# A change to a kernel

A Trainium2 kernel in Tile for eight cores. Each change is traced through the code before it is run; then its result is given, and at the end why.

## The inputs

From the reference program:

~~~python
kernel_name = 'mk_prb_d1_jaxref_r4_57c1df'
_drawn_inputs = setup_float32
def setup_float32(seed: int=0):
    np.random.seed(seed)
    _w = jnp.asarray
    def _L0_attn_setup():
        import jax, jax.numpy as jnp
        import numpy as np
        HEADS = 16
        DIM_HEAD = 64
        B, T, C = (4, 512, 256)
        def apply_rope(x):
            d = x.shape[-1]
            seq_len = x.shape[1]
            inv_freq = 1.0 / 10000.0 ** (jnp.arange(0, d, 2, dtype=jnp.float32) / d)
            pos = jnp.arange(seq_len, dtype=jnp.float32)
            ang = pos[:, None] * inv_freq[None, :]
            sin = jnp.sin(ang)[None]
            cos = jnp.cos(ang)[None]
            x1, x2 = (x[..., 0::2], x[..., 1::2])
            rot = jnp.stack([x1 * cos - x2 * sin, x1 * sin + x2 * cos], axis=-1)
            return rot.reshape(x.shape)
        key = jax.random.key(0)
        ks = jax.random.split(key, 6)
        inner = HEADS * DIM_HEAD
        w = 0.02
        return {'x': jax.random.normal(ks[0], (B, T, C), dtype=jnp.float32), 'Wq': jax.random.normal(ks[1], (C, inner), dtype=jnp.float32) * w, 'Wk': jax.random.normal(ks[2], (C, inner), dtype=jnp.float32) * w, 'Wv': jax.random.normal(ks[3], (C, inner), dtype=jnp.float32) * w, 'Wo': jax.random.normal(ks[4], (inner, C), dtype=jnp.float32) * w, 'bo': jnp.zeros((C,), dtype=jnp.float32)}
    _L0_attn_in = _L0_attn_setup()
    def _L0_ffn_setup():
        import jax, jax.numpy as jnp
        import numpy as np
        B, S, D, E, H, K = (64, 512, 256, 32, 1024, 8)
        key = jax.random.key(0)
        k0, k1, k2, k3 = jax.random.split(key, 4)
        x = jax.random.normal(k0, (B, S, D), jnp.float32)
        gate_w = jax.random.normal(k1, (E, D), jnp.float32) * (1.0 / np.sqrt(D))
        gate_b = jnp.zeros((E,), jnp.float32)
        w1 = jax.random.normal(k2, (E, D + 1, H), jnp.float32) * (1.0 / np.sqrt(D + 1))
        w2 = jax.random.normal(k3, (E, H + 1, D), jnp.float32) * (1.0 / np.sqrt(H + 1))
        return {'x': x, 'gate_w': gate_w, 'gate_b': gate_b, 'w1': w1, 'w2': w2}
    _L0_ffn_in = _L0_ffn_setup()
    _d = {'L0_attn_x': _L0_attn_in['x'], 'L0_attn_Wq': _L0_attn_in['Wq'], 'L0_attn_Wk': _L0_attn_in['Wk'], 'L0_attn_Wv': _L0_attn_in['Wv'], 'L0_attn_Wo': _L0_attn_in['Wo'], 'L0_attn_bo': _L0_attn_in['bo'], 'L0_ffn_gate_w': _L0_ffn_in['gate_w'], 'L0_ffn_gate_b': _L0_ffn_in['gate_b'], 'L0_ffn_w1': _L0_ffn_in['w1'], 'L0_ffn_w2': _L0_ffn_in['w2']}
    _x0 = _d['L0_attn_x']
    _d['L0_attn_x'] = jax.random.normal(jax.random.fold_in(jax.random.key(0), 1), (4, 1024, 256), dtype=_x0.dtype)
    del _x0
    return _d
def setup_float32(seed=0):
    import zlib
    import numpy as np
    out = dict(_drawn_inputs(seed))
    spreads = {'L0_attn_bo': (0.0, 0.1), 'L0_ffn_gate_b': (0.0, 0.1)}
    factors = {'L0_attn_Wq': 8.0, 'L0_attn_Wk': 8.0, 'L0_attn_Wv': 3.311, 'L0_attn_Wo': 3.303}
    for name, (base, spread) in spreads.items():
        noise = np.random.default_rng([zlib.crc32(name.encode()), seed]).standard_normal(out[name].shape)
        drawn = base * np.exp(spread * noise) if base else spread * noise
        out[name] = jnp.asarray(drawn.astype(out[name].dtype))
    for name, factor in factors.items():
        out[name] = (out[name] * factor).astype(out[name].dtype)
    return out
def setup_inputs():
    return {k: jnp.asarray(v).astype(jnp.bfloat16) for k, v in setup_float32(0).items()}
~~~

## The kernel

This version passes the check below.

~~~python
from contextlib import ExitStack
import numpy as np
import concourse.bass as bass
import concourse.tile as tile
from concourse import mybir
from concourse.libnrt import get_dma_mask_from_physical, PhysicalAddress
from concourse.replica_groups import logical_to_physical_core_id
BF = mybir.dt.bfloat16
F32 = mybir.dt.float32
ALU = mybir.AluOpType
ACTF = mybir.ActivationFunctionType
def input_shard_spec():
    return {
        "L0_attn_x": (("core_a", "core_b"), None, None),
        "L0_attn_Wq": (None, "hbm"),
        "L0_attn_Wk": (None, "hbm"),
        "L0_attn_Wv": (None, "hbm"),
        "L0_attn_Wo": ("hbm", None),
        "L0_ffn_gate_w": ("hbm", None),
        "L0_ffn_gate_b": ("hbm",),
        "L0_ffn_w1": (("hbm", "core_a", "core_b"), None, None),
        "L0_ffn_w2": (("hbm", "core_a", "core_b"), None, None),
    }
def _bf16(a):
    import ml_dtypes
    return np.ascontiguousarray(a.astype(ml_dtypes.bfloat16))
def _tables():
    d = np.arange(128) % 64
    inv = 1.0 / 10000.0 ** ((2.0 * (d // 2)) / 64.0)
    ang = inv.astype(np.float32)[:, None] * np.arange(1024, dtype=np.float32)[None, :]
    sign = np.where(d % 2 == 0, -1.0, 1.0)[:, None]
    return _bf16(np.stack([np.cos(ang), np.sin(ang) * sign], axis=1))
def kernel(tc, ins, outs):
    nc = tc.nc
    x_d = ins["L0_attn_x"]
    out_d = outs[0]
    T, C, HD = 1024, 256, 512
    NT = 8
    E = mybir.EngineType
    tab_d = nc.inline_tensor(_tables(), name="ropetab")
    id_d = nc.inline_tensor(_bf16(np.eye(128)), name="identm")
    es = ExitStack()
    with es:
        cpool = es.enter_context(tc.tile_pool(name="const", bufs=1))
        wpool = es.enter_context(tc.tile_pool(name="work", bufs=2))
        ptpool = es.enter_context(tc.tile_pool(name="pt", bufs=3))
        ps2 = es.enter_context(tc.tile_pool(name="ps2", bufs=3, space=bass.MemoryType.PSUM))
        ps1 = es.enter_context(tc.tile_pool(name="ps1", bufs=2, space=bass.MemoryType.PSUM))
        es.enter_context(tc.manual_schedule())
        def S2():
            return ps2.tile([128, 2, 512], F32, tag="s", name="s")
        def S1():
            return ps1.tile([128, 512], F32, tag="m", name="m")
        def S1b():
            return ps1.tile([128, 1024], BF, tag="m", name="mb")
        x_sb = cpool.tile([128, NT, C], BF, name="x_sb")
        x_v = x_d[:, :, :].rearrange("o (t p) c -> p (o t) c", p=128)
        ident = cpool.tile([128, 128], BF, name="ident")
        wq = cpool.tile([128, 2, HD], BF, name="wq")
        wk = cpool.tile([128, 2, HD], BF, name="wk")
        wv = cpool.tile([128, 2, HD], BF, name="wv")
        wqs = cpool.tile([128, 2, HD], BF, name="wqs")
        wks = cpool.tile([128, 2, HD], BF, name="wks")
        tab = cpool.tile([128, 2, T], BF, name="tab")
        gw = cpool.tile([16, C], BF, name="gw")
        gb = cpool.tile([16, 1], BF, name="gb")
        gbf = cpool.tile([16, 1], F32, name="gbf")
        wo = cpool.tile([128, 4, C], BF, name="wo")
        w1 = cpool.tile([128, 4, 2, 1024], BF, name="w1")
        w1b = cpool.tile([4, 1024], BF, name="w1b")
        w2 = cpool.tile([128, 4, 8, C], BF, name="w2")
        w2b = cpool.tile([4, C], BF, name="w2b")
        stats = cpool.tile([128, NT, 6], F32, name="stats")
        mv = cpool.tile([128, NT, 2], F32, name="mv")
        rstd = cpool.tile([128, NT], F32, name="rstd")
        nmr = cpool.tile([128, NT], F32, name="nmr")
        veps = cpool.tile([128, NT], F32, name="veps")
        mhalf = cpool.tile([128, 2], F32, name="mhalf")
        xn = cpool.tile([128, NT, C], BF, name="xn")
        xnT = cpool.tile([128, 2, T], BF, name="xnT")
        qz = cpool.tile([128, 2, 4, T], BF, name="qz")
        kt = cpool.tile([128, 4, T], BF, name="kt")
        v_sb = cpool.tile([128, NT, 8, 65], BF, name="v_sb")
        o_sb = cpool.tile([128, NT, HD], BF, name="o_sb")
        rec = cpool.tile([128, 4, 4, 4], F32, name="rec")
        mT = cpool.tile([128, T], BF, name="mT")
        oT = cpool.tile([128, C], BF, name="oT")
        m_tok = cpool.tile([128, NT, 16], BF, name="m_tok")
        snd1 = cpool.tile([128, 8, 8], BF, name="snd1")
        rcv1 = cpool.tile([128, 8, 8], BF, name="rcv1")
        snd2 = cpool.tile([128, 8, 8], BF, name="snd2")
        rcv2 = cpool.tile([128, 8, 8], BF, name="rcv2")
        gwT = cpool.tile([128, 2, 16], BF, name="gwT")
        ex = cpool.tile([16, T], F32, name="ex")
        rp = cpool.tile([16, T], F32, name="rp")
        lg = cpool.tile([16, T], F32, name="lg")
        mx = cpool.tile([16, 8], F32, name="mx")
        mxe = cpool.tile([16, 8], F32, name="mxe")
        nmx = cpool.tile([16, 1], F32, name="nmx")
        sm = cpool.tile([16, 1], F32, name="sm")
        rs = cpool.tile([16, 1], F32, name="rs")
        drs = cpool.tile([16, 16], BF, name="drs")
        mt = cpool.tile([128, 2, 4, 4], BF, name="mt")
        hT = cpool.tile([128, 128], BF, name="hT")
        orv = cpool.tile([128, 2, 4, 4], BF, name="orv")
        part = cpool.tile([128, NT, C], BF, name="part")
        half_in = cpool.tile([128, 4, C], BF, name="half_in")
        red = cpool.tile([128, 4, C], BF, name="red")
        fin = cpool.tile([128, 4, 8, C], BF, name="fin")
        half = cpool.tile([128, 128], BF, name="half")
        oneh = ident[0:4, 0:4].unsqueeze(2).to_broadcast([4, 4, 4])
        o_v = out_d[:, :, :].rearrange("b (t p) c -> p b t c", p=128)
        def ldw(w, n):
            return dict(out=w[:], in_=ins["L0_attn_" + n][:, :].rearrange("(c p) n -> p c n", p=128))
        def ld_tab(a, b, eng):
            eng.dma_start(out=tab[:, :, a:b], in_=tab_d[:, :, a:b])
        def ld_w1(e, c):
            nc.sync.dma_start(out=w1[:, e, c], in_=ins["L0_ffn_w1"][e, c * 128:(c + 1) * 128, :])
        def ld_w2(e, h):
            nc.sync.dma_start(out=w2[:, e, 4 * h:4 * h + 4], in_=ins["L0_ffn_w2"][e, 512 * h:512 * h + 512, :].rearrange("(k p) o -> p k o", p=128))
        def zero(eng, a, b):
            for h in range(2):
                eng.memset(qz[64 - 64 * h:128 - 64 * h, h, :, a:b], 0.0)
        def ln_a(k):
            sl = slice(2 * k, 2 * k + 2)
            for t in (2 * k, 2 * k + 1):
                nc.vector.bn_stats(out=stats[:, t, :], in_=x_sb[:, t, :])
            for t in (2 * k, 2 * k + 1):
                nc.vector.bn_aggr(out=mv[:, t, :], in_=stats[:, t, :])
            nc.vector.tensor_scalar(out=veps[:, sl], in0=mv[:, sl, 1], scalar1=1e-5, scalar2=None, op0=ALU.add)
            nc.gpsimd.tensor_tensor(out=rstd[:, sl], in0=veps[:, sl], in1=mhalf[:], op=ALU.pow)
        def ln_b(k, act=False, eng=None):
            sl = slice(2 * k, 2 * k + 2)
            nc.vector.scalar_tensor_tensor(out=nmr[:, sl], in0=mv[:, sl, 0], scalar=-1.0, in1=rstd[:, sl], op0=ALU.mult, op1=ALU.mult)
            for t in (2 * k, 2 * k + 1):
                if act and t % 2 == 1:
                    nc.scalar.activation(out=xn[:, t, :], in_=x_sb[:, t, :], func=ACTF.Identity, scale=rstd[:, t:t + 1], bias=nmr[:, t:t + 1])
                else:
                    (eng or nc.vector).tensor_scalar(out=xn[:, t, :], in0=x_sb[:, t, :], scalar1=rstd[:, t:t + 1], scalar2=nmr[:, t:t + 1], op0=ALU.mult, op1=ALU.add)
        def tr(k, act=False):
            tk = slice(256 * k, 256 * k + 256)
            tp = S1b()
            for c in range(2):
                for i2 in range(2):
                    o = (c * 2 + i2) * 128
                    nc.tensor.transpose(out=tp[:, o:o + 128], in_=xn[:, 2 * k + i2, c * 128:(c + 1) * 128], identity=ident[:])
            src = tp[:, 0:512].rearrange("p (c t) -> p c t", c=2)
            if act:
                nc.scalar.copy(out=xnT[:, :, tk], in_=src)
            else:
                nc.vector.tensor_copy(out=xnT[:, :, tk], in_=src)
        st = {}
        def pj_m(k, qi, p0=0, p1=4):
            tk = slice(256 * k, 256 * k + 256)
            w = (wq, wk)[qi]
            if p0 == 0:
                st["ps", k, qi] = S2()[:].rearrange("p a (b t) -> p (a b) t", b=2)
            pv = st["ps", k, qi]
            for p in range(p0, p1):
                for c in range(2):
                    nc.tensor.matmul(pv[:, p, :], w[:, c, p * 128:(p + 1) * 128], xnT[:, c, tk], start=(c == 0), stop=(c == 1))
        def pj_e(k, qi, p0=0, p1=4):
            if p0 == 0:
                for n in ("xt", "xr", "t1", "t2"):
                    st[n, k, qi] = wpool.tile([128, 4, 256], BF, tag=n, name=n, bufs={"xt": 4, "xr": 3}.get(n, 2))
            xt, xr = st["xt", k, qi][:, p0:p1], st["xr", k, qi][:, p0:p1]
            nc.scalar.copy(out=xt, in_=st["ps", k, qi][:, p0:p1])
            nc.sync.dma_start(out=xr[0::2], in_=xt[1::2])
            (nc.gpsimd if k < 1 else nc.sync).dma_start(out=xr[1::2], in_=xt[0::2])
        def rp_1(k, qi, p0=0, p1=4):
            tk = slice(256 * k, 256 * k + 256)
            t1_eng(k).tensor_tensor(out=st["t1", k, qi][:, p0:p1], in0=st["xt", k, qi][:, p0:p1], in1=tab[:, 0, tk].unsqueeze(1).to_broadcast([128, p1 - p0, 256]), op=ALU.mult)
        def rp_2(k, qi, p0=0, p1=4):
            tk = slice(256 * k, 256 * k + 256)
            t1, t2 = st["t1", k, qi][:, p0:p1], st["t2", k, qi][:, p0:p1]
            nc.vector.tensor_tensor(out=t2, in0=st["xr", k, qi][:, p0:p1], in1=tab[:, 1, tk].unsqueeze(1).to_broadcast([128, p1 - p0, 256]), op=ALU.mult)
            if qi == 1:
                nc.vector.tensor_tensor(out=kt[:, p0:p1, tk], in0=t1, in1=t2, op=ALU.add)
            else:
                for h in range(2):
                    r = slice(64 * h, 64 * h + 64)
                    nc.vector.tensor_tensor(out=qz[r, h, p0:p1, tk], in0=t1[r], in1=t2[r], op=ALU.add)
        def swp(qi, eng):
            for o in range(2):
                w, ws = (wq, wk)[qi], (wqs, wks)[qi]
                (eng.copy if eng is nc.scalar else eng.tensor_copy)(out=ws[:, :, o::2], in_=w[:, :, 1 - o::2])
        def t1_eng(k):
            return nc.gpsimd if k == 3 else nc.vector
        def sw_m(k, qi, p0):
            tk = slice(256 * k, 256 * k + 256)
            pv = S2()[:].rearrange("p a (b t) -> p (a b) t", b=2)
            st["ps0", k, qi, p0] = pv
            for s in range(2):
                for p in range(2):
                    for c in range(2):
                        w = ((wq, wk), (wqs, wks))[s][qi]
                        nc.tensor.matmul(pv[:, 2 * s + p, :], w[:, c, (p0 + p) * 128:(p0 + p + 1) * 128], xnT[:, c, tk], start=(c == 0), stop=(c == 1))
        def sw_e(k, qi, p0):
            st["xt0", k, qi, p0] = wpool.tile([128, 4, 256], BF, tag="xt", name="xt0", bufs=4)
            nc.scalar.copy(out=st["xt0", k, qi, p0], in_=st["ps0", k, qi, p0])
        def sw_r(k, qi, p0):
            tk = slice(256 * k, 256 * k + 256)
            x0 = st["xt0", k, qi, p0][:].rearrange("p (s a) t -> p s a t", s=2)
            tt = wpool.tile([128, 2, 2, 256], BF, tag="t1", name="tt", bufs=2)
            nc.vector.tensor_tensor(out=tt[:], in0=x0, in1=tab[:, :, tk].unsqueeze(2).to_broadcast([128, 2, 2, 256]), op=ALU.mult)
            if qi == 1:
                nc.vector.tensor_tensor(out=kt[:, p0:p0 + 2, tk], in0=tt[:, 0], in1=tt[:, 1], op=ALU.add)
            else:
                for h in range(2):
                    r = slice(64 * h, 64 * h + 64)
                    nc.vector.tensor_tensor(out=qz[r, h, p0:p0 + 2, tk], in0=tt[r, 0], in1=tt[r, 1], op=ALU.add)
        def pv_m(k):
            ps = S2()
            for i2 in range(2):
                t = 2 * k + i2
                for c in range(2):
                    nc.tensor.matmul(ps[:, i2, :], xnT[:, c, t * 128:(t + 1) * 128], wv[:, c, :], start=(c == 0), stop=(c == 1))
            st["pv", k] = ps
        def pv1(t):
            ps = S1()
            for c in range(2):
                nc.tensor.matmul(ps[:], xnT[:, c, t * 128:(t + 1) * 128], wv[:, c, :], start=(c == 0), stop=(c == 1))
            nc.scalar.copy(out=v_sb[:, t, :, 0:64], in_=ps[:].rearrange("p (h d) -> p h d", h=8))
        def pv_e(k):
            nc.scalar.copy(out=v_sb[:, 2 * k:2 * k + 2, :, 0:64], in_=st["pv", k][:].rearrange("p i (h d) -> p i h d", h=8))
        units = [(k, p, u) for k in range(4) for p in range(4) for u in [k] + list(range(k))]
        def s_mm(k, p, u):
            ps = S2()
            for jj in range(2):
                j = 2 * u + jj
                q0 = 256 * k + (128 if j == 2 * k + 1 else 0)
                N = 256 * (k + 1) - q0
                nc.tensor.matmul(
                    ps[:, jj, 0:2 * N].rearrange("p (i h q) -> p i h q", h=2, q=128),
                    kt[:, p, j * 128:(j + 1) * 128],
                    qz[:, :, p, q0:q0 + N].rearrange("p h (i q) -> p i h q", q=128), start=True, stop=True)
            st["s", k, p, u] = ps
        def s_exp(k, p, u):
            if u == k:
                st["pt", k, p] = ptpool.tile([128, 4096], BF, tag="pt", name="pt")
            pt = st["pt", k, p]
            W = 1024 if u < k else 768
            nc.scalar.activation(out=pt[:, 1024 * u:1024 * u + W], in_=st["s", k, p, u][:].rearrange("p a b -> p (a b)")[:, 0:W], func=ACTF.Exp, scale=0.125)
            if u == k:
                dv = pt[:, 1024 * k:1024 * k + 1024].rearrange("p (j b x) -> p j b x", j=2, x=128)[:, :, 0:2, :]
                nc.gpsimd.affine_select(out=dv, in_=dv, pattern=[[0, 2], [0, 2], [1, 128]], compare_op=ALU.is_ge, fill=0.0, base=0, channel_multiplier=-1)
        def blk(pt, k, j, i2, h):
            o = j * 512 + (256 if (i2 == 1 and j <= 2 * k) else 0) + h * 128
            return pt[:, o:o + 128]
        def av(k, p):
            pt = st["pt", k, p]
            ps = S1()
            pv = ps[:, 0:260].rearrange("p (n d) -> p n d", n=4)
            for i2 in range(2):
                i = 2 * k + i2
                for h in range(2):
                    for j in range(i + 1):
                        nc.tensor.matmul(pv[:, i2 * 2 + h, :], blk(pt, k, j, i2, h), v_sb[:, j, 2 * p + h, :], start=(j == 0), stop=(j == i))
            return lambda: av_norm(k, p, pv)
        def av_norm(k, p, pv):
            nc.vector.reciprocal(out=rec[:, p, k, :].unsqueeze(2), in_=pv[:, :, 64:65])
            nc.vector.tensor_tensor(
                out=o_sb[:, 2 * k:2 * k + 2, 128 * p:128 * p + 128].rearrange("p i (h d) -> p i h d", h=2),
                in0=pv[:, :, 0:64].rearrange("p (i h) d -> p i h d", i=2),
                in1=rec[:, p, k, :].rearrange("p (i h) -> p i h", i=2).unsqueeze(3).to_broadcast([128, 2, 2, 64]),
                op=ALU.mult)
        def av_part(k, p, u, first, last):
            pt = st["pt", k, p]
            if first:
                st["avp"] = S1()
            pv = st["avp"][:, 0:260].rearrange("p (n d) -> p n d", n=4)
            for i2 in range(2):
                i = 2 * k + i2
                for h in range(2):
                    js = [j for j in (2 * u, 2 * u + 1) if j <= i]
                    for j in js:
                        nc.tensor.matmul(pv[:, i2 * 2 + h, :], blk(pt, k, j, i2, h), v_sb[:, j, 2 * p + h, :], start=(first and i2 == 0 and h == 0 and j == js[0]), stop=(last and j == js[-1]), skip_group_check=True)
            if last:
                av_norm(k, p, pv)
        def rt_gw():
            tp = S1b()
            for c in range(2):
                nc.tensor.transpose(out=tp[:, c * 16:(c + 1) * 16], in_=gw[:, c * 128:(c + 1) * 128], identity=ident[0:16, 0:16])
            nc.vector.tensor_copy(out=gwT[:].rearrange("p c e -> p (c e)"), in_=tp[:, 0:32])
            nc.vector.tensor_copy(out=gbf[:], in_=gb[:])
        def rt_log():
            ps = S2()
            for n in range(2):
                for c in range(2):
                    nc.tensor.matmul(ps[0:16, n, :], gwT[:, c, :], xnT[:, c, n * 512:(n + 1) * 512], start=(c == 0), stop=(c == 1))
            st["lg"] = ps
        def rt_lge():
            nc.scalar.activation(out=lg[:].rearrange("p (a b) -> p a b", a=2), in_=st["lg"][0:16, :, :], func=ACTF.Identity, bias=gbf[:])
        def rt_max():
            nc.vector.max(out=mx[:], in_=lg[:])
            nc.vector.tensor_scalar(out=nmx[:], in0=mx[:, 0:1], scalar1=-1.0, scalar2=None, op0=ALU.mult)
        def rt_exp():
            nc.scalar.activation(out=ex[:], in_=lg[:], func=ACTF.Exp, bias=nmx[:], accum_out=sm[:])
            nc.scalar.activation(out=mxe[:], in_=mx[:], func=ACTF.Exp, bias=nmx[:])
        def rt_sel():
            nc.vector.match_replace(out=rp[:], in_to_replace=mxe[:], in_values=ex[:], imm_value=0.0)
            nc.vector.reciprocal(out=rs[:], in_=sm[:])
            nc.vector.tensor_scalar(out=drs[:], in0=ident[0:16, 0:16], scalar1=rs[:], scalar2=None, op0=ALU.mult)
        def rt_sub():
            nc.vector.tensor_tensor(out=mT[0:16, :], in0=ex[:], in1=rp[:], op=ALU.subtract)
        def rt_tok():
            ps = S1()
            for t in range(NT):
                nc.tensor.matmul(ps[:, t * 16:(t + 1) * 16], mT[0:16, t * 128:(t + 1) * 128], drs[:], start=True, stop=True)
            nc.vector.tensor_copy(out=m_tok[:].rearrange("p t e -> p (t e)"), in_=ps[:, 0:128])
        def rt_mrg():
            ps = S1()
            for c in range(2):
                for t in range(NT):
                    nc.tensor.matmul(ps[:, c * 16:(c + 1) * 16], xn[:, t, c * 128:(c + 1) * 128], m_tok[:, t, :], start=(t == 0), stop=(t == NT - 1))
            for hh in range(2):
                nc.vector.tensor_copy(
                    out=snd1[:].rearrange("p (b s) (c e) -> p b s c e", s=2, c=2)[:, :, hh],
                    in_=ps[:, 0:32].rearrange("p (c b e) -> p b c e", c=2, b=4))
        def ffn_in():
            nc.vector.tensor_copy(
                out=mt[:].rearrange("p c e b -> p b c e").unsqueeze(2),
                in_=rcv1[:].rearrange("p (b s) (c e) -> p b s c e", s=2, c=2)[:, :, bass.ds(hh_v, 1)])
        def ffn_1(e):
            if e == 0:
                st["h"] = S2()
            ps = st["h"][:, 0, :]
            if e == 0:
                for k in range(8):
                    nc.tensor.matmul(ps[:, k * 16:(k + 1) * 16], w1b[:, k * 128:(k + 1) * 128], oneh, start=(k == 0), stop=False, skip_group_check=True)
            for k in range(8):
                o = (k * 4 + e) * 4
                for c in range(2):
                    nc.tensor.matmul(ps[:, o:o + 4], w1[:, e, c, k * 128:(k + 1) * 128], mt[:, c, e, :], start=False, stop=(c == 1), skip_group_check=True)
        def ffn_g():
            nc.scalar.activation(out=hT[:], in_=st["h"][:, 0, 0:128], func=ACTF.Gelu)
        def ffn_2():
            ps = S1()
            for c in range(2):
                nc.tensor.matmul(ps[:, c * 16:(c + 1) * 16], w2b[:, c * 128:(c + 1) * 128], oneh, start=(c == 0), stop=False, skip_group_check=True)
            for c in range(2):
                for e in range(4):
                    o = (c * 4 + e) * 4
                    for k in range(8):
                        nc.tensor.matmul(ps[:, o:o + 4], w2[:, e, k, c * 128:(c + 1) * 128], hT[:, (k * 4 + e) * 4:(k * 4 + e) * 4 + 4], start=False, stop=(k == 7), skip_group_check=True)
            for hh in range(2):
                nc.vector.tensor_copy(
                    out=snd2[:].rearrange("p (b s) (c e) -> p b s c e", s=2, c=2)[:, :, hh],
                    in_=ps[:, 0:32].rearrange("p (c e b) -> p b c e", c=2, e=4))
        def ffn_back():
            nc.vector.tensor_copy(
                out=orv[:].rearrange("p c b e -> p b c e").unsqueeze(2),
                in_=rcv2[:].rearrange("p (b s) (c e) -> p b s c e", s=2, c=2)[:, :, bass.ds(hh_v, 1)])
            tp = S1b()
            for c in range(2):
                nc.tensor.transpose(out=tp[0:16, c * 128:(c + 1) * 128], in_=orv[:, c].rearrange("p b e -> p (b e)"), identity=ident[:])
            nc.vector.tensor_scalar(out=oT[0:16, :], in0=tp[0:16, 0:256], scalar1=rs[:], scalar2=None, op0=ALU.mult)
        def ft(i):
            tp = S1b()
            for p in range(4):
                nc.tensor.transpose(out=tp[:, p * 128:(p + 1) * 128], in_=o_sb[:, i, p * 128:(p + 1) * 128], identity=ident[:])
            ot = wpool.tile([128, 4, 128], BF, tag="ot", name="ot", bufs=6)
            nc.vector.tensor_copy(out=ot[:].rearrange("p k q -> p (k q)"), in_=tp[:, 0:512])
            st["ot", i] = ot
        def psum_out(i, pv, ps_, first, last):
            if first:
                nc.tensor.matmul(pv, mT[:, i * 128:(i + 1) * 128], oT[:], start=True, stop=False, skip_group_check=True)
            for n, (w_, p) in enumerate(ps_):
                nc.tensor.matmul(pv, w_, wo[:, p, :], start=False, stop=(last and n == len(ps_) - 1), skip_group_check=True)
        def fw(i):
            pv = S1()[:, 0:C]
            psum_out(i, pv, [(st["ot", i][:, p, :], p) for p in range(4)], True, True)
            nc.vector.scalar_tensor_tensor(out=part[:, i, :], in0=x_sb[:, i, :], scalar=0.5, in1=pv, op0=ALU.mult, op1=ALU.add)
        def last_t(p0, p1):
            tp = S1b()
            w = (p1 - p0) * 128
            for i2 in range(2):
                for p in range(p0, p1):
                    o = i2 * w + (p - p0) * 128
                    nc.tensor.transpose(out=tp[:, o:o + 128], in_=o_sb[:, 6 + i2, p * 128:(p + 1) * 128], identity=ident[:])
            ot = wpool.tile([128, 2, p1 - p0, 128], BF, tag="otl%d" % p0, name="otl", bufs=1)
            nc.vector.tensor_copy(out=ot[:].rearrange("p i k q -> p (i k q)"), in_=tp[:, 0:2 * w])
            st["otl", p0] = ot
        def last_x():
            st["acc"] = S2()
            for i2 in range(2):
                nc.tensor.matmul(st["acc"][:, i2, 0:C], half[:], x_sb[:, 6 + i2, :], start=True, stop=False, skip_group_check=True)
                nc.tensor.matmul(st["acc"][:, i2, 0:C], mT[:, (6 + i2) * 128:(7 + i2) * 128], oT[:], start=False, stop=False, skip_group_check=True)
        def last_w(p0, p1):
            for i2 in range(2):
                psum_out(6 + i2, st["acc"][:, i2, 0:C], [(st["otl", p0][:, i2, p - p0, :], p) for p in range(p0, p1)], False, False)
        def last_end():
            tp = S1b()
            ot = wpool.tile([128, 2, 128], BF, tag="ote", name="ote", bufs=1)
            for i2 in range(2):
                nc.tensor.transpose(out=tp[:, i2 * 128:(i2 + 1) * 128], in_=o_sb[:, 6 + i2, 384:512], identity=ident[:])
            nc.vector.tensor_copy(out=ot[:].rearrange("p i q -> p (i q)"), in_=tp[:, 0:256])
            for i2 in range(2):
                psum_out(6 + i2, st["acc"][:, i2, 0:C], [(ot[:, i2, :], 3)], False, True)
            for i2 in range(2):
                (nc.vector.tensor_copy if i2 else nc.scalar.copy)(out=part[:, 6 + i2, :], in_=st["acc"][:, i2, 0:C])
        with tc.collective(replica_groups=[list(range(8))], shared_outs=[rcv1[:], rcv2[:], half_in[:], fin[:]], sems=10) as cc:
            sems = cc.sems
            def a2a_1():
                cc.remote_dma_broadcast_einops(rcv1[:], snd1[:], remote_sem=sems[0], rearrange="R p S f -> S p R f")
                cc.wait_inc(sems[0], 16, acquire=[rcv1[:]])
            def a2a_2():
                cc.remote_dma_broadcast_einops(rcv2[:], snd2[:], remote_sem=sems[1], rearrange="R p S f -> S p R f")
                cc.wait_inc(sems[1], 16, acquire=[rcv2[:]])
            def core(arm, r):
                return logical_to_physical_core_id(arm.logical - arm.logical % 8 + r, arm.node_id_4)
            def p2p(arm, out, in_, r, sem):
                dst = core(arm, r)
                pa = PhysicalAddress.from_phys(dst, node_id=arm.node_id_4)
                cc.remote_dma(out, in_, remote_sem=sem, pid=pa.pnc, routing_id=pa.rid, dma_engine_mask=get_dma_mask_from_physical(arm.pa.phys, dst))
            def arrivals(arm, srcs, r):
                return sum(get_dma_mask_from_physical(core(arm, q), core(arm, r)).bit_count() for q in srcs)
            def send(k):
                for arm in tc.SwitchCoreId([E.Pool], n=256):
                    me = arm.logical % 8
                    p2p(arm, half_in[:, k], part[:, 2 * k + 1 - me % 2], me ^ 1, sems[2 + k])
                    cc.wait_inc(sems[2 + k], arrivals(arm, [me ^ 1], me), acquire=[half_in[:, k]])
            def add(k):
                nc.vector.tensor_tensor(out=red[:, k].unsqueeze(1), in0=part[:, 2 * k:2 * k + 2][:, bass.ds(hh_v, 1)], in1=half_in[:, k].unsqueeze(1), op=ALU.add)
            def gather(k):
                for arm in tc.SwitchCoreId([E.Pool], n=256):
                    me = arm.logical % 8
                    p2p(arm, fin[:, k, me], red[:, k], 0, sems[6 + k])
                    if me == 0:
                        cc.wait_inc(sems[6 + k], arrivals(arm, range(8), 0), acquire=[fin[:, k]])
            def store(k):
                for arm in tc.SwitchCoreId([E.SP] + [E.Activation] * (k == 3), n=256):
                    if arm.logical % 8 == 0:
                        for t in range(2):
                            (nc.scalar if k == 3 and t else nc.sync).dma_start(out=o_v[:, :, 2 * k + t, :], in_=fin[:, k].rearrange("p (b t) c -> p b t c", t=2)[:, :, t, :])
            def ld_bias():
                nc.sync.dma_start(out=w1b[:], in_=ins["L0_ffn_w1"][:, 256, :])
                nc.sync.dma_start(out=w2b[:], in_=ins["L0_ffn_w2"][:, 1024, :])
                nc.sync.dma_start(out=wo[:], in_=ins["L0_attn_Wo"][:, :].rearrange("(k p) n -> p k n", p=128))
            warm = cpool.tile([128, 512], BF, name="warm")
            nc.vector.memset(warm[:], 0.0)
            zero(nc.vector, 0, 256)
            nc.sync.dma_start(out=x_sb[:, 0:2, :], in_=x_v[:, 0:2, :])
            nc.scalar.dma_start(**ldw(wk, "Wk"))
            nc.scalar.dma_start(**ldw(wq, "Wq"))
            nc.sync.dma_start(out=ident[:], in_=id_d[:, :])
            ld_tab(0, 256, nc.sync)
            nc.scalar.dma_start(out=x_sb[:, 2:4, :], in_=x_v[:, 2:4, :])
            nc.sync.dma_start(**ldw(wv, "Wv"))
            nc.sync.dma_start(out=x_sb[:, 4:8, :], in_=x_v[:, 4:8, :])
            ld_tab(256, 1024, nc.sync)
            nc.gpsimd.memset(mhalf[:], -0.5)
            nc.gpsimd.memset(mT[:], 0.5)
            nc.gpsimd.memset(oT[:], 0.0)
            pid = nc.vector.partition_id()
            hh_v = nc.vector.snap(pid % 2)
            wps = S2()
            for _ in range(9):
                nc.tensor.matmul(wps[:, 0, :], warm[:, 0:128], warm[:], start=True, stop=True)
            ln_a(0)
            swp(1, nc.vector)
            swp(0, nc.scalar)
            ln_b(0)
            ln_a(1)
            nc.gpsimd.memset(v_sb[:, :, :, 64:65], 1.0)
            zero(nc.gpsimd, 256, 512)
            zero(nc.gpsimd, 512, 1024)
            tr(0, act=True)
            sw_m(0, 1, 0)
            sw_e(0, 1, 0)
            sw_m(0, 0, 0)
            sw_e(0, 0, 0)
            ln_b(1)
            sw_r(0, 1, 0)
            tr(1, act=True)
            sw_r(0, 0, 0)
            sw_m(0, 1, 2)
            sw_e(0, 1, 2)
            sw_m(0, 0, 2)
            sw_e(0, 0, 2)
            sw_m(1, 1, 0)
            sw_e(1, 1, 0)
            sw_r(0, 1, 2)
            sw_r(0, 0, 2)
            ln_a(2)
            ln_b(2, eng=nc.gpsimd)
            def aux():
                nc.gpsimd.tensor_scalar(out=half[:], in0=ident[:], scalar1=0.5, scalar2=None, op0=ALU.mult)
                nc.sync.dma_start(out=gw[:], in_=ins["L0_ffn_gate_w"][:, :])
                nc.sync.dma_start(out=gb[:], in_=ins["L0_ffn_gate_b"][:].unsqueeze(1))
                nc.sync.dma_start(out=oT[32:33, :], in_=ins["L0_attn_bo"][:].unsqueeze(0))
            pre = {
                0: [(sw_m, 1, 0, 0)],
                1: [(sw_m, 1, 1, 2)],
                2: [(sw_m, 1, 0, 2), (tr, 2, True), (pv1, 0), (pv1, 1)],
            }
            plan = {
                0: [(sw_r, 1, 1, 0)],
                1: [(sw_e, 1, 0, 0), (sw_r, 1, 0, 0), (sw_e, 1, 1, 2), (aux,), (ld_w1, 0, 0), (ld_w1, 0, 1)],
                2: [(sw_r, 1, 1, 2), (sw_e, 1, 0, 2), (sw_r, 1, 0, 2), (pv1, 2), (ld_w1, 1, 0)],
                3: [(pv1, 3), (pj_m, 2, 1), (pj_e, 2, 1), (ln_a, 3), (ln_b, 3, False, nc.gpsimd), (ld_w1, 1, 1)],
                4: [(pj_m, 2, 0), (pj_e, 2, 0), (tr, 3), (rp_1, 2, 1), (ld_w1, 2, 0)],
                5: [(rt_gw,), (rt_log,), (rp_1, 2, 0), (ld_w1, 2, 1)],
                6: [(rt_lge,), (rp_2, 2, 1), (pv_m, 2), (ld_w1, 3, 0)],
                7: [(pv_e, 2), (rt_max,), (rp_2, 2, 0), (ld_w1, 3, 1), (ld_bias,)],
                8: [(rt_exp,), (pj_m, 3, 1), (ld_w2, 0, 0), (ld_w2, 0, 1), (ld_w2, 1, 0), (pj_e, 3, 1)],
                9: [(rt_sel,), (ld_w2, 1, 1), (ld_w2, 2, 0), (ld_w2, 2, 1), (pj_m, 3, 0), (pj_e, 3, 0)],
                10: [(rt_sub,), (rt_tok,), (ld_w2, 3, 0), (ld_w2, 3, 1), (pv_m, 3), (pv_e, 3)],
                11: [(rt_mrg,), (a2a_1,), (rp_1, 3, 1), (ft, 0)],
                12: [(rp_1, 3, 0), (rp_2, 3, 1), (ft, 1)],
                13: [(ffn_in,), (rp_2, 3, 0)],
                14: [(ffn_1, 0), (ffn_1, 1)],
                15: [(ffn_1, 2), (ffn_1, 3)],
                16: [(ft, 2)],
                17: [(ffn_g,), (ft, 3)],
                18: [(ffn_2,), (a2a_2,)],
                22: [(ffn_back,)],
                23: [(fw, 0)],
                24: [(fw, 1), (send, 0)],
                25: [(fw, 2), (ft, 4)],
                26: [(fw, 3), (send, 1), (add, 0), (gather, 0)],
                27: [(ft, 5)],
                28: [(fw, 4)],
                29: [(fw, 5), (send, 2), (add, 1), (gather, 1), (store, 0)],
                33: [(add, 2), (gather, 2), (store, 1)],
                34: [(last_x,)],
                35: [(last_t, 0, 2), (store, 2)],
                37: [(last_w, 0, 2), (av_part, 3, 3, 3, True, False), (last_t, 2, 3)],
                38: [(av_part, 3, 3, 0, False, False), (last_w, 2, 3)],
                39: [(av_part, 3, 3, 1, False, False)],
            }
            n = len(units)
            due = []
            s_mm(*units[0])
            s_mm(*units[1])
            for i in range(n):
                for f, *args in pre.get(i, []):
                    f(*args)
                if i + 2 < n:
                    s_mm(*units[i + 2])
                s_exp(*units[i])
                norms = []
                while due and due[0][0] <= i:
                    norms.append(av(*due.pop(0)[1]))
                if i >= 34:
                    for f in norms:
                        f()
                    norms = []
                if i + 1 < n and units[i + 1][:2] != units[i][:2]:
                    due.append((i + 2 if units[i][0] == 0 else i + 1, units[i][:2]))
                for f, *args in plan.get(i, []):
                    f(*args)
                for f in norms:
                    f()
            av_part(3, 3, 2, False, True)
            last_end()
            send(3)
            add(3)
            gather(3)
            store(3)
~~~

## The check

Each version is built for the chip and then run in the instruction-level simulator with its race detector on. The run must end, and the outputs must be finite and agree with the reference within bounds. A version can fail by a data race, a semaphore race, a deadlock, NaN or inf, wrong values, a read of memory that it has not written, or a refusal by the build. The simulator fills memory that was never written with NaN and refuses most reads of bytes that still belong to an earlier tile. Tile gives a tile its slot at its first write; tiles of one tag take their slots in the order in which the code first writes them, while other ready work may be reordered; a deadlock over slots is found when the kernel is built.

## Change 1, to the kernel above

~~~diff
--- before.py
+++ after.py
@@ -216,16 +216,19 @@
                 for c in range(2):
                     nc.tensor.matmul(ps[:, i2, :], xnT[:, c, t * 128:(t + 1) * 128], wv[:, c, :], start=(c == 0), stop=(c == 1))
             st["pv", k] = ps
-        def pv1(t):
-            ps = S1()
+        def pv1_m(t):
+            ps = st["pv1", t] = S1()
             for c in range(2):
                 nc.tensor.matmul(ps[:], xnT[:, c, t * 128:(t + 1) * 128], wv[:, c, :], start=(c == 0), stop=(c == 1))
-            nc.scalar.copy(out=v_sb[:, t, :, 0:64], in_=ps[:].rearrange("p (h d) -> p h d", h=8))
+        def pv1_e(t):
+            nc.scalar.copy(out=v_sb[:, t, :, 0:64], in_=st["pv1", t][:].rearrange("p (h d) -> p h d", h=8))
         def pv_e(k):
             nc.scalar.copy(out=v_sb[:, 2 * k:2 * k + 2, :, 0:64], in_=st["pv", k][:].rearrange("p i (h d) -> p i h d", h=8))
         units = [(k, p, u) for k in range(4) for p in range(4) for u in [k] + list(range(k))]
         def s_mm(k, p, u):
             ps = S2()
+            if k < 2:
+                nc.tensor.matmul(ps[:, 0, :], warm[:, 0:128], warm[:], start=True, stop=True)
             for jj in range(2):
                 j = 2 * u + jj
                 q0 = 256 * k + (128 if j == 2 * k + 1 else 0)
@@ -483,7 +486,6 @@
             sw_r(0, 1, 2)
             sw_r(0, 0, 2)
             ln_a(2)
-            ln_b(2, eng=nc.gpsimd)
             def aux():
                 nc.gpsimd.tensor_scalar(out=half[:], in0=ident[:], scalar1=0.5, scalar2=None, op0=ALU.mult)
                 nc.sync.dma_start(out=gw[:], in_=ins["L0_ffn_gate_w"][:, :])
@@ -492,17 +494,17 @@
             pre = {
                 0: [(sw_m, 1, 0, 0)],
                 1: [(sw_m, 1, 1, 2)],
-                2: [(sw_m, 1, 0, 2), (tr, 2, True), (pv1, 0), (pv1, 1)],
+                2: [(pv1_m, 0), (pv1_m, 1), (sw_m, 1, 0, 2)],
             }
             plan = {
-                0: [(sw_r, 1, 1, 0)],
-                1: [(sw_e, 1, 0, 0), (sw_r, 1, 0, 0), (sw_e, 1, 1, 2), (aux,), (ld_w1, 0, 0), (ld_w1, 0, 1)],
-                2: [(sw_r, 1, 1, 2), (sw_e, 1, 0, 2), (sw_r, 1, 0, 2), (pv1, 2), (ld_w1, 1, 0)],
-                3: [(pv1, 3), (pj_m, 2, 1), (pj_e, 2, 1), (ln_a, 3), (ln_b, 3, False, nc.gpsimd), (ld_w1, 1, 1)],
-                4: [(pj_m, 2, 0), (pj_e, 2, 0), (tr, 3), (rp_1, 2, 1), (ld_w1, 2, 0)],
-                5: [(rt_gw,), (rt_log,), (rp_1, 2, 0), (ld_w1, 2, 1)],
-                6: [(rt_lge,), (rp_2, 2, 1), (pv_m, 2), (ld_w1, 3, 0)],
-                7: [(pv_e, 2), (rt_max,), (rp_2, 2, 0), (ld_w1, 3, 1), (ld_bias,)],
+                0: [(sw_r, 1, 1, 0), (ln_b, 2, False, nc.gpsimd)],
+                1: [(sw_e, 1, 0, 0), (sw_r, 1, 0, 0), (aux,), (ld_w1, 0, 0), (ld_w1, 0, 1)],
+                2: [(sw_e, 1, 1, 2), (pv1_e, 0), (pv1_e, 1), (sw_r, 1, 1, 2), (ld_w1, 1, 0)],
+                3: [(sw_e, 1, 0, 2), (sw_r, 1, 0, 2), (pv1_m, 2), (pv1_e, 2), (pv1_m, 3), (pv1_e, 3), (tr, 2), (ln_a, 3), (ld_w1, 1, 1)],
+                4: [(pj_m, 2, 1), (pj_e, 2, 1), (ln_b, 3, False, nc.gpsimd), (ld_w1, 2, 0)],
+                5: [(pj_m, 2, 0), (pj_e, 2, 0), (rp_1, 2, 1), (rp_2, 2, 1), (tr, 3), (ld_w1, 2, 1)],
+                6: [(rt_gw,), (rt_log,), (rp_1, 2, 0), (pv_m, 2), (ld_w1, 3, 0)],
+                7: [(rt_lge,), (pv_e, 2), (rt_max,), (rp_2, 2, 0), (ld_w1, 3, 1), (ld_bias,)],
                 8: [(rt_exp,), (pj_m, 3, 1), (ld_w2, 0, 0), (ld_w2, 0, 1), (ld_w2, 1, 0), (pj_e, 3, 1)],
                 9: [(rt_sel,), (ld_w2, 1, 1), (ld_w2, 2, 0), (ld_w2, 2, 1), (pj_m, 3, 0), (pj_e, 3, 0)],
                 10: [(rt_sub,), (rt_tok,), (ld_w2, 3, 0), (ld_w2, 3, 1), (pv_m, 3), (pv_e, 3)],
~~~

### Trace

1. The diff, hunk by hunk.
 - `pv1` splits into `pv1_m` (two matmuls into an `S1()` tile, PSUM tag "m", 2 slots) and `pv1_e` (the ScalarE copy into `v_sb[:, t, :, 0:64]`).
 - `s_mm` gains, for `k < 2`, a matmul of `warm` into `ps[:, 0, :]` (tag "s", 3 slots).
 - The call `ln_b(2, eng=nc.gpsimd)` leaves the prologue and moves to plan 0.
 - `pre[2]` becomes `pv1_m` 0, `pv1_m` 1, `sw_m(1, 0, 2)`; `tr(2)` leaves it.
 - Plans 0 to 7 are reshuffled: `sw_e(1,1,2)` and `pv1_e` 0, 1 go to plan 2; `sw_e(1,0,2)`, `pv1_m/e` 2, 3 and `tr(2)` go to plan 3; `pj` 2, `ln_b(3)`, `tr(3)`, `rt_gw`, `rt_log` and `rt_lge` shift by one slot or so.

2. The warm matmul in `s_mm`. Does it spoil the score sums? It writes all 512 columns of bank 0 of the tile with `start=True, stop=True`. The jj=0 score matmul follows with `start=True`, which, as the Trainium skill's PSUM page states for `first_mm`, clears the bank's bits and overwrites. For jj=0, q0 = 256k, so N = 256 and 2N = 512 columns: every warm column is overwritten. Bank 1 is not touched. `warm` is `[128, 512]` BF, set to zero by `nc.vector.memset(warm[:], 0.0)` in the prologue. PE matmuls complete in program order, so the zeros land first.

3. The "s" slots over the first trips. Does the later `sw_e` order block PE? The first writes run s0, s1, sw(1,0,0), s2, sw(1,1,2), s3, sw(1,0,2), s4. ScalarE runs exp0, exp1, sw_e(1,0,0), exp2, sw_e(1,1,2), pv1_e 0, pv1_e 1, exp3, sw_e(1,0,2).
 - s2 needs exp0, which needs only s0.
 - sw(1,1,2) needs exp1, and s3 needs sw_e(1,0,0), whose source is already written.
 - sw(1,0,2) needs exp2, and s4 needs sw_e(1,1,2).
 None of these releases waits on a later PE instruction, so the "s" tag is free of a cycle through s4.

4. `ln_b(2)` in plan 0. Are its inputs present? `ln_a(2)` stays in the prologue and writes `mv` and `rstd` for tiles 4 and 5. `xn` 4, 5 is first read by `tr(2)`, now in plan 3, which follows in the code. `xnT` columns 512 to 767 are first read by `pj_m(2, 1)` in plan 4, after `tr(2)`. That chain closes.

5. The split `pv1` and its reader. The reader is `av`, whose matmuls take `v_sb[:, j, 2 * p + h, :]`, 65 columns. When is the first `av` emitted? `units[0]` to `units[3]` are (0,0,0), (0,1,0), (0,2,0), (0,3,0). At i=0 the test `units[i + 1][:2] != units[i][:2]` holds and `due.append((i + 2 if units[i][0] == 0 else i + 1, ...))` stores (2, (0, 0)). At i=1 it stores (3, (0, 1)).

6. Trip i=2 in code order: `pre[2]` (pv1_m 0, pv1_m 1, sw_m(1,0,2)), `s_mm(*units[4])`, `s_exp(*units[2])`, then `while due and due[0][0] <= i: norms.append(av(...))`, and only then `plan.get(2)`, which holds `(pv1_e, 0), (pv1_e, 1)`. Calling `av` emits its matmuls at once; only the normalisation is deferred. So `av(0, 0)` precedes both copies in code order. Formerly `pv1` 0 and 1 stood whole in `pre[2]`, ahead of it.

7. What does `av(0, 0)` then read? For i2=0 it reads tile j=0, and for i2=1 tiles j=0 and 1, heads 0 and 1, columns 0 to 64. The only earlier write to `v_sb` is the memset of `[:, :, :, 64:65]`. Columns 0 to 63 have no earlier writer. The dependency recorded by code order is therefore the reverse: pv1_e 0 and pv1_e 1 write bytes that `av(0, 0)` reads earlier in the code, so each must wait until those PE reads finish.

8. What does `av(0, 0)` itself wait for? It calls `ps = S1()`. Tag "m" has `bufs=2`. The tiles before it are `tr(0)` and `tr(1)`, both emptied by ScalarE copies in the prologue, then pv1_m 0 and pv1_m 1. Those two take both slots. Their only readers are pv1_e 0 and pv1_e 1, so neither slot is freed before one of these copies is done.

9. The cycle. The first matmul of `av(0, 0)` needs a "m" slot, hence pv1_e 0 or pv1_e 1. pv1_e 0 writes `v_sb[:, 0, :, 0:64]`, read by `av(0, 0)` at j=0, so it waits for `av(0, 0)`. pv1_e 1 writes `v_sb[:, 1, :, 0:64]`, read by `av(0, 0)` at i2=1, j=1, so it waits likewise. Could another engine break the loop? Both copies sit on ScalarE, and no other instruction reads the two PSUM tiles. Could `av` move after the copies? The write-after-read edges forbid it.

10. The remaining places, briefly. In plan 3 each `pv1_m` is followed by its own `pv1_e`, and v tiles 2 and 3 are first needed by `av(1, 0)`, due at i=6, so they come in time. `rt_log` in plan 6 reads `xnT` to column 1023, after `tr(3)` in plan 5. `rt_lge`, `rt_max` and `rt_exp` keep their order across plans 7 and 8.

11. Weighing. Two faults share one cause: `av(0, 0)` is emitted before the copies that feed it. The unwritten read would show only if the matmul ran. It cannot run, because its slot is held by tiles whose readers wait for it. The cycle lies on every schedule and is over slots, so the build should find it before any simulated read. The forecast is a deadlock.

Verdict before the run: it deadlocks (chance of passing: 2 in 100).

### Result

The version deadlocked.

~~~text
concourse.bass_interp.DeadlockException: Deadlock detected!
Tile m_390 (needed by I-391, InstMatmult from kernel.py::261) is waiting for a slot of tag 'm' (without tag= or offset=, a tile's tag is its name) of pool 'ps1' (bufs=2); all of that tag's slots are held by m_368, m_371.
If the tiles on a line above must be live at the same time, raise bufs= for their tag or give some of them another tag.
Core 0, ins I-392, InstMatmult from kernel.py::261 deadlocked waiting for instruction I-391, InstMatmult from kernel.py::261 to start in instruction I-392
Core 0, ins I-393, InstMatmult from kernel.py::261 deadlocked waiting for instruction I-391, InstMatmult from kernel.py::261 to start in instruction I-393
Core 0, ins I-396, InstMatmult from kernel.py::261 deadlocked waiting for instruction I-392, InstMatmult from kernels/tile_own_b
~~~

## Trying a fix

Step 9 found it: m_390, needed by I-391, is the tile of `av(0, 0)`, and m_368 and m_371, holding both "m" slots, are those of `pv1_m` 0 and 1. The repair must emit both `pv1_e` copies before that `av`; the end of `pre[2]` does so and keeps the split.

~~~diff
--- before.py
+++ after.py
@@ -495,10 +495,10 @@
                 0: [(sw_m, 1, 0, 0)],
                 1: [(sw_m, 1, 1, 2)],
-                2: [(pv1_m, 0), (pv1_m, 1), (sw_m, 1, 0, 2)],
+                2: [(pv1_m, 0), (pv1_m, 1), (sw_m, 1, 0, 2), (pv1_e, 0), (pv1_e, 1)],
             }
             plan = {
                 0: [(sw_r, 1, 1, 0), (ln_b, 2, False, nc.gpsimd)],
                 1: [(sw_e, 1, 0, 0), (sw_r, 1, 0, 0), (aux,), (ld_w1, 0, 0), (ld_w1, 0, 1)],
-                2: [(sw_e, 1, 1, 2), (pv1_e, 0), (pv1_e, 1), (sw_r, 1, 1, 2), (ld_w1, 1, 0)],
+                2: [(sw_e, 1, 1, 2), (sw_r, 1, 1, 2), (ld_w1, 1, 0)],
                 3: [(sw_e, 1, 0, 2), (sw_r, 1, 0, 2), (pv1_m, 2), (pv1_e, 2), (pv1_m, 3), (pv1_e, 3), (tr, 2), (ln_a, 3), (ld_w1, 1, 1)],
                 4: [(pj_m, 2, 1), (pj_e, 2, 1), (ln_b, 3, False, nc.gpsimd), (ld_w1, 2, 0)],
~~~

The copies now precede `av(0, 0)`, so it reads written values and gets a freed "m" slot. ScalarE runs them before exp2, on which `sw_m(1, 0, 2)` waits for its "s" slot; they need only the two earlier `pv1_m`, so no new cycle forms. Exp3 waits for `av(0, 0)` to free one of three "pt" slots, and s5 follows that `av`. The reshuffled plans 3 to 7 also keep writers ahead of readers; a hidden race there is the remaining risk. Chance of passing: 91 in 100.

The patched version passed the check.

The run confirms that both copies ahead of `av(0, 0)` cure the fault, and that no other fault that the check reports hid behind it; the patched version was not run on a chip. Neither copy was moved alone. The patch gives up the copies' place behind exp2 and `sw_e(1, 1, 2)` on ScalarE. Emitting them between `s_exp` and the `while due` loop in trip 2 would keep them behind exp2, but no run tested that.

## Why change 1 failed

The rule comes from the code and the message: a tile's slot frees only after all uses of the tile finish, and program order turns a read followed by a write of the same bytes into a wait. Before the change, `pv1` stood whole in `pre[2]`, so each copy preceded the first `av` in the code, fed it, and freed its "m" tile for it.

On a chip. The build stops while the instructions are being ordered, so no program exists and nothing reaches a chip.

The trace in hindsight. The forecast was right. Step 6 decided it, by setting `av(0, 0)` before `pv1_e` in trip 2; steps 8 and 9 closed the cycle over the two "m" slots. The second fault named, the read of `v_sb` columns 0 to 63 before any write, shares the cause. The patched version does not have it, since both copies stand in `pre[2]`, ahead of `av(0, 0)`. The message does not bear on the warm matmul of step 2; the patched version still carries it.

To carry over. When a producer is split into a matmul part and a later copy, find the trip in which the first consumer of the copied buffer is emitted, and check that the copy stands before it and that the held PSUM tiles leave the consumer a slot.
